# A change to a kernel

A Trainium2 kernel in Tile for eight cores. Each change is traced through the code before it is run; then its result is given, and at the end why.

## The inputs

From the reference program:

~~~python
kernel_name = 'mk_xattn_ffn_d1_seqx_r4_e6dd6f'
~~~

The reference program's inputs, by name, type and shape, before any split over the cores:

~~~text
x: bfloat16 [32, 128, 512]
ctx_2048: bfloat16 [32, 128, 512]
mask_Bx1xSxS_fk0: bfloat16 [32, 1, 128, 128]
L0_xattn_Wq: bfloat16 [512, 512]
L0_xattn_Wk: bfloat16 [512, 512]
L0_xattn_Wv: bfloat16 [512, 512]
L0_xattn_Wo: bfloat16 [512, 512]
L0_xattn_gate: bfloat16 [1, 32, 1, 1]
L0_ffn_router_w: bfloat16 [8, 512]
L0_ffn_w1: bfloat16 [8, 704, 512]
L0_ffn_w2: bfloat16 [8, 512, 352]
~~~

## The kernel

This version passes the check below. Parts that the changes do not touch are left out, as marked.

~~~python
import numpy as np
import ml_dtypes
from contextlib import ExitStack
from concourse import mybir
import concourse.bass as bass
from concourse.replica_groups import get_cc_xor_peer_info
BF = mybir.dt.bfloat16
F32 = mybir.dt.float32
F16 = mybir.dt.float16
ACT = mybir.ActivationFunctionType
ALU = mybir.AluOpType
AX = mybir.AxisListType
ENG = mybir.EngineType
NBLK = 11
NT = 2
T0 = 1
GROUP = [list(range(8))]
ALLC = ("core_a", "core_b", "hbm")
MT = [(0, 128), (128, 128), (256, 96)]
def input_shard_spec():
    return {
        "x": (ALLC, None, None),
        "ctx_2048": (ALLC, None, None),
        "mask_Bx1xSxS_fk0": (ALLC, None, None, None),
        "L0_ffn_w1": (ALLC, None, None),
        "L0_ffn_w2": (ALLC, None, None),
    }
def _consts():
# ... lines 29 to 34 left out
    ident = np.eye(128, dtype=np.float32)
# ... lines 36 to 44 left out
def kernel(tc, ins, outs):
    nc = tc.nc
    x, ctx, mask = ins["x"], ins["ctx_2048"], ins["mask_Bx1xSxS_fk0"]
# ... lines 48 to 53 left out
    with ExitStack() as es:
        P1 = es.enter_context(tc.sbuf_pool(name="const", bufs=1))
        W3 = es.enter_context(tc.sbuf_pool(name="work3", bufs=3))
        ea = ExitStack()
        PA = ea.enter_context(tc.sbuf_pool(name="attn", bufs=1))
        WK = ea.enter_context(tc.sbuf_pool(name="work", bufs=2))
        WT = ea.enter_context(tc.sbuf_pool(name="workt", bufs=3))
        ew = ExitStack()
        PSU = es.enter_context(tc.psum_pool(name="psu", bufs=6))
        PSO = es.enter_context(tc.psum_pool(name="pso", bufs=2))
        def sc():
            return PSU.tile([128, 512], F32, name="sc", tag="u")
        def pm():
            return PSU.tile([128, 512], F32, name="pm", tag="u")
        def pmb():
            return PSU.tile([128, 1024], BF, name="pmb", tag="u")
        xs = PA.tile([128, 4, 512], BF, name="xs")
        cs = PA.tile([128, 4, 512], BF, name="cs")
        wq = PA.tile([128, 4, 512], BF, name="wq")
        wk = PA.tile([128, 4, 512], BF, name="wk")
        wv = PA.tile([128, 4, 512], BF, name="wv")
        wo = PA.tile([128, 4, 512], BF, name="wo")
        ident = P1.tile([128, 128], BF, name="ident")
        gt = PA.tile([128, 32], BF, name="gt")
        rope = PA.tile([128, 4, 16], F32, name="rope")
        ms = PA.tile([128, 4, 128], BF, name="ms")
        PW = ew.enter_context(tc.sbuf_pool(name="wts", bufs=1))
        w1 = PW.tile([128, 6, 512], BF, name="w1")
        w2 = PW.tile([128, 4, 352], BF, name="w2")
        w1d, w2d = ins["L0_ffn_w1"], ins["L0_ffn_w2"]
        wr = lambda n: ins[n].rearrange("(k p) n -> p k n", p=128)
        cst = P1.tile([128, 321], BF, name="cst")
        tri, iota, tri8 = cst[:, 0:128], cst[:, 128:256], cst[:, 256:320]
        tokid = P1.tile([128, NT], F16, name="tokid")
        sel = P1.tile([8, 8, 128], BF, name="sel")
        ones = P1.tile([128, 128], BF, name="ones")
        rw = PW.tile([8, 512], BF, name="rw")
        gts = PA.tile([128, 32], F32, name="gts")
        nc.scalar.preload_act_table_set("exp_and_others")
        ld = nc.sync.dma_start
        ld(xs[:, 0, :], x[0, :, :])
        ld(ident[:], ident_d[:])
        ld(cs[:, 0, :], ctx[0, :, :])
        ld(wk[:], wr("L0_xattn_Wk"))
        ld(wq[:], wr("L0_xattn_Wq"))
        ld(rope[:].rearrange("p a b -> p (a b)"), rope_d[:])
        ld(wv[:], wr("L0_xattn_Wv"))
        ld(xs[:, 1, :], x[1, :, :])
        for g in range(2):
            for m, (o, n) in enumerate(MT):
                ld(w1[:n, g * 3 + m, :], w1d[0, g * 352 + o : g * 352 + o + n, :])
        ld(cs[:, 1, :], ctx[1, :, :])
# ... lines 106 to 115 left out
        NB = 3
        QA, KA, AKA, VA, AVA = [], [], [], [], []
        nhalf = P1.tile([128, 4], F32, name="nhalf")
        nc.gpsimd.memset(nhalf[:], -0.5)
        nc.gpsimd.memset(ones[:], 1.0)
        for i in range(NB):
            if i < 2:
                eng = (nc.vector, nc.gpsimd)[i]
                q = PA.tile([128, 32, 32], BF, name=f"qa{i}")
                k = PA.tile([128, 32, 32], BF, name=f"ka{i}")
                ak = PA.tile([128, 32, 32], BF, name=f"aka{i}")
# ... lines 127 to 131 left out
            v = PA.tile([128, 32, 17], BF, name=f"va{i}")
            nc.gpsimd.memset(v[:, :, 16:17], 1.0)
            av = PA.tile([128, 32, 17], BF, name=f"ava{i}")
            nc.gpsimd.memset(av[:, :, 16:17], 1.0)
            VA.append(v); AVA.append(av)
        x2 = P1.tile([128, 4, 512], F32, name="x2")
        OH = P1.tile([128, 2, 4, 8], BF, name="OH")
        OM = P1.tile([128, 4, 8], BF, name="OM")
        CW = P1.tile([128, 4, 2], F32, name="CW")
        SL = P1.tile([128, 2, NT], mybir.dt.uint32, name="SL")
        h2T3 = P1.tile([128, 4, 128], BF, name="h2T3")
        cwT = P1.tile([8, 128], BF, name="cwT")
        h2d = nc.dram_tensor("h2d", [NT * 128, 512], BF)
        yd = nc.dram_tensor("yd", [NBLK * 128, 512], BF)
        negM = PA.tile([128, 4], F32, name="negM")
        mk = PA.tile([128, 4], BF, name="mk")
        rcs = PA.tile([128, 4, 4, 2, 8], F32, name="rcs")
        def rstd(mv, n):
            v = WK.tile([128, n], F32, name=f"rv{n}")
            y = WK.tile([128, n], F32, name=f"ry{n}")
            nc.gpsimd.tensor_scalar(v[:], mv[:, :, 1], 1e-5, None, ALU.add)
            nc.gpsimd.tensor_tensor(y[:], v[:], nhalf[:, 0:n], ALU.pow)
            return y
        def stats(mv, i, src):
            st = WK.tile([128, 6], F32, name="st")
            nc.vector.bn_stats(st[:], src)
            nc.vector.bn_aggr(mv[:, i, :], st[:])
        def norm(dst, src, mv, rs, i):
            nc.vector.tensor_scalar(dst, src, mv[:, i, 0:1], rs[:, i : i + 1], ALU.subtract, ALU.mult)
        def transpose4(dst, src, eng):
            pt = pmb()
            for k in range(4):
                nc.tensor.transpose(pt[:, k * 128 : k * 128 + 128], src[:, k * 128 : k * 128 + 128], ident[:])
            v = pt[:, :512].rearrange("p (k t) -> p k t", k=4)
            if eng == "act":
                nc.scalar.copy(dst, v)
            else:
                nc.vector.tensor_copy(dst, v)
        def proj(xT, w):
            p = pm()
            for k in range(4):
                nc.tensor.matmul(p[:], xT[:, k, :], w[:, k, :], start=(k == 0), stop=(k == 3))
            return p
        def transposeG(dst, src, g0, g1, eng):
            pt = pmb()
            for g in range(g0, g1):
                nc.tensor.transpose(pt[:, (g - g0) * 128 : (g - g0) * 128 + 128], src[:, g * 4 : g * 4 + 4, :].rearrange("p a b -> p (a b)"), ident[:])
            v = pt[:, : (g1 - g0) * 128].rearrange("p (g t) -> p g t", t=128)
            if eng == "act":
                nc.scalar.copy(dst, v)
            else:
                nc.vector.tensor_copy(dst, v)
        def rope_mul(p, c, s):
            qs = WK.tile([128, 32, 16], BF, name="qs")
            nc.scalar.copy(qs[:].rearrange("p h d -> p (h d)"), p[:])
            t1 = WK.tile([128, 32, 16], BF, name="t1")
            t2 = WK.tile([128, 32, 16], BF, name="t2")
            for hf in range(2):
                nc.gpsimd.tensor_tensor(
                    t2[:, :, hf * 8 : hf * 8 + 8], qs[:, :, (1 - hf) * 8 : (1 - hf) * 8 + 8],
                    rope[:, s : s + 1, hf * 8 : hf * 8 + 8].broadcast_to([128, 32, 8]), ALU.mult)
            nc.gpsimd.tensor_tensor(t1[:], qs[:], rope[:, c : c + 1, :].broadcast_to([128, 32, 16]), ALU.mult)
            return t1, t2
        def masks():
            pt = pmb()
            for b in range(4):
                nc.tensor.transpose(pt[:, b * 128 : b * 128 + 128], ms[:, b, :], ident[:])
            nc.vector.tensor_reduce(mk[:], pt[:, :512].rearrange("p (b q) -> p b q", b=4), AX.X, ALU.max)
            nc.vector.tensor_reduce(negM[:], ms[:], AX.X, ALU.max)
            nc.vector.tensor_scalar(negM[:], negM[:], -1.0, None, ALU.mult)
        state = {}
        hs = PA.tile([128, 4, 512], BF, name="hs")
        def ln1(b):
            yield [f"x{b}"], "D.7 G.7", []
            mv = WK.tile([128, 1, 2], F32, name="mv1")
            stats(mv, 0, xs[:, b, :])
            rs = rstd(mv, 1)
            yield [], "D.32", [f"hs{b}"]
            norm(hs[:, b, :], xs[:, b, :], mv, rs, 0)
        def front(b):
            i = b % NB
            fe, FE = ("act", "A.5") if b < 2 else ("dve", "D.35")
            f8, F8 = ("act", "A.95") if b < 2 else ("dve", "D.6")
            yield [f"c{b}", f"fa{b - 2}", f"fb{b - 3}", f"bk{b - 3}"], "P.27 " + FE, []
            Q, K, AK = QA[b % 2], KA[b % 2], AKA[b % 2]
            hT = WK.tile([128, 4, 128], BF, name="hT")
            cT = WK.tile([128, 4, 128], BF, name="cT")
            KT = WT.tile([128, 2, 8, 128], BF, name="KT")
            QT = WK.tile([128, 8, 128], BF, name="QT")
            QT2 = WT.tile([128, 8, 128], BF, name="QT2")
            state[b] = (KT, QT, QT2)
            transpose4(cT[:], cs[:, b, :], fe)
            yield ["wk"], "P1.05 A.48", []
            p = proj(cT, wk)
            nc.scalar.copy(AK[:, :, 0:16], p[:].rearrange("p (h d) -> p h d", d=16))
            yield [f"hs{b}"], "P.27 A.48", []
            transpose4(hT[:], hs[:, b, :], "act")
            yield ["wq", "rope"], "P1.05 A.48 G2.4", [f"tq{b}"]
            p = proj(hT, wq)
            tq = rope_mul(p, 0, 1)
            yield [], "P.53 " + F8, [f"kt1{b}"]
            transposeG(KT[:, 1, :, :], AK, 0, 8, f8)
            yield [], "P1.05 A.48 G2.4", [f"tk{b}"]
            p = proj(hT, wk)
            tk = rope_mul(p, 2, 3)
            yield ["wv"], "P1.05 A.48", []
            p = proj(hT, wv)
            nc.scalar.copy(VA[i][:, :, 0:16], p[:].rearrange("p (h d) -> p h d", d=16))
            yield [f"tq{b}", f"fb{b - 2}"], "D.34 P.53 D.6", [f"qt{b}"]
            nc.vector.tensor_tensor(Q[:, :, 0:16], tq[0][:], tq[1][:], ALU.add)
            transposeG(QT[:], Q, 0, 8, "dve")
            yield ["wv"], "P1.05 A.48", []
            p = proj(cT, wv)
            nc.scalar.copy(AVA[i][:, :, 0:16], p[:].rearrange("p (h d) -> p h d", d=16))
            yield [f"tk{b}", "mk"], "D.45 P.53 " + F8, [f"fa{b}"]
            nc.vector.tensor_tensor(K[:, :, 0:16], tk[0][:], tk[1][:], ALU.add)
            nc.vector.tensor_copy(K[:, :, 16:17], mk[:, b : b + 1].unsqueeze(2).broadcast_to([128, 32, 1]))
            transposeG(KT[:, 0, :, :], K, 0, 8, f8)
        def rowmax(b):
            yield [f"qt{b}", f"kt1{b}"], "P.35 D1.2", []
            Q = QA[b % 2]
            KT, QT, QT2 = state[b]
            m = WK.tile([128, 8, 4], F32, name="m")
            def smax(j2):
                ts = [sc(), sc()]
                for g in range(8):
                    for dj in range(2):
                        j = j2 + dj
                        nc.tensor.matmul(ts[dj][:, g * 64 : g * 64 + 64], QT[32 * j : 32 * j + 16, g, :],
                                         KT[32 * j : 32 * j + 16, 1, g, 0:64], start=True, stop=True, skip_group_check=True)
                for dj in range(2):
                    nc.vector.tensor_reduce(m[:, :, j2 + dj], ts[dj][:].rearrange("p (a k) -> p a k", a=8), AX.X, ALU.max)
            smax(0)
            yield [], "P.35 D1.6", [f"m0{b}"]
            smax(2)
            nc.vector.tensor_scalar(Q[:, :, 17], m[:].rearrange("p g j -> p (g j)"), -1.0, -60.0, ALU.mult, ALU.add)
            yield [f"m0{b}"], "P.53 D.6", [f"q0{b}", f"q1{b}", f"fb{b}"]
            transposeG(QT2[:], Q, 0, 8, "dve")
        atts = {}
        def back(b):
            yield [f"q0{b}", f"fa{b}", f"bk{b - 1}"], "", []
            i = b % NB
            KT, QT, QT2 = state[b]
            att = WK.tile([128, 512], BF, name="att")
            atts[b] = att
            def scores(u, s):
                ts = [sc(), sc()]
                qq = QT2
                g4, j2 = (u // 2) * 4, (u % 2) * 2
                for a in range(4):
                    for k in range(2):
                        j = j2 + k
                        g = g4 + a
                        c = a * 128
                        nc.tensor.matmul(ts[k][:, c : c + 128], KT[32 * j : 32 * j + 32, s, g, :],
                                         qq[32 * j : 32 * j + 32, g, :], start=True, stop=True, skip_group_check=True)
                ps = []
                for k in range(2):
                    pT = W3.tile([128, 4, 128], BF, name="pT", bufs=4)
                    nc.scalar.activation(pT[:].rearrange("p a k -> p (a k)"), ts[k][:], ACT.Exp,
                                         bias=(negM[:, b : b + 1] if s == 0 else 0.0))
                    ps.append(pT)
                return ps
            def av(O, u, s, ps):
                vv = (VA, AVA)[s][i]
                g4, j2 = (u // 2) * 4, (u % 2) * 2
                for k in range(2):
                    for a in range(4):
                        nc.tensor.matmul(O[:, s, a * 2 + k, :], ps[k][:, a, :], vv[:, (g4 + a) * 4 + j2 + k, :],
                                         start=True, stop=True, skip_group_check=True)
            def finish(O, u):
                g4, j2 = (u // 2) * 4, (u % 2) * 2
                rc = rcs[:, b, u, :, :]
                nc.vector.reciprocal(rc, O[:, :, :, 16])
                rv = rc[:, 1, :].rearrange("p (a k) -> p a k", k=2)
                nc.vector.tensor_tensor(rv, rv, gts[:].rearrange("p (g j) -> p g j", j=4)[:, g4 : g4 + 4, j2 : j2 + 2], ALU.mult)
                o1 = WK.tile([128, 2, 8, 16], F32, name="o1")
                nc.vector.tensor_tensor(o1[:], O[:, :, :, 0:16], rc.unsqueeze(3).broadcast_to([128, 2, 8, 16]), ALU.mult)
                ov_ = att[:].rearrange("p (g j d) -> p g j d", j=4, d=16)[:, g4 : g4 + 4, j2 : j2 + 2, :]
                of = o1[:].rearrange("p s (a k) d -> p s a k d", k=2)
                nc.gpsimd.tensor_tensor(ov_, of[:, 0], of[:, 1], ALU.add)
            units = [(u, s) for u in range(4) for s in range(2)]
            Os, ps = {}, {}
            for n in range(9):
                if n < 8:
                    u, s = units[n]
                    yield [f"q{u // 2}{b}", f"fa{b}", f"bk{b - 1}"], "P.27 A.97", [f"p{b}{n}"]
                    ps[n] = scores(u, s)
                if n > 0:
                    u, s = units[n - 1]
                    g = [f"o{b}"] if n == 8 else []
                    yield [f"p{b}{n - 1}"], "P.24" + (" D.17 D.15 D.4 G.42" if s else ""), g + ([f"bk{b}"] if n == 8 else [])
                    if s == 0:
                        Ot = PSO.tile([128, 512], F32, name="O")
                        Os[u] = Ot[:, :272].rearrange("p (s h d) -> p s h d", s=2, d=17)
                    av(Os[u], u, s, ps[n - 1])
                    if s == 1:
                        finish(Os[u], u)
        def tail(b):
            yield [f"o{b}"], "P.27 A.48", []
            aT = WK.tile([128, 4, 128], BF, name="aT")
            transpose4(aT[:], atts[b], "act")
            yield ["wo"], "P1.05 D.6 D.75 D.15 G.7", [f"r{b}"]
            p = proj(aT, wo)
            nc.vector.tensor_tensor(x2[:, b, :], p[:], xs[:, b, :], ALU.add)
            mv = WK.tile([128, 1, 2], F32, name="mv1")
            stats(mv, 0, x2[:, b, :])
            rs = rstd(mv, 1)
            yield [f"r{b}"], "D.46", [f"h{b}"]
            h2 = WK.tile([128, 512], BF, name="h2")
            norm(h2[:], x2[:, b, :], mv, rs, 0)
            yield [f"h{b}"], "P.27 A.48", []
            sp, ti = T0 <= b < T0 + NT, b - T0
            h2T = h2T3
            if sp:
                nc.sync.dma_start(h2d[ti * 128 : ti * 128 + 128, :], h2[:])
                h2T = WK.tile([128, 4, 128], BF, name="h2T")
            transpose4(h2T[:], h2, "act")
            yield ["rT"], "P.13 D.2 D.2 D.2 A.2", [f"e{b}"]
            p = pm()
            for k in range(4):
                nc.tensor.matmul(p[:, :8], h2T[:, k, :], rT[:, k, :], start=(k == 0), stop=(k == 3))
            lg = WK.tile([128, 8], F32, name="lg")
            nc.vector.tensor_copy(lg[:], p[:, :8])
            tp = WK.tile([128, 8], F32, name="tp")
            nc.vector.max(tp[:], lg[:])
            mi = WK.tile([128, 8], mybir.dt.uint32, name="mi")
            nc.vector.max_index(mi[:], tp[:], lg[:])
            mf = WK.tile([128, 2, 1], F32, name="mf")
            nc.vector.tensor_copy(mf[:, :, 0], mi[:, 0:2])
            dl = WK.tile([128, 1], F32, name="dl")
            nc.vector.tensor_tensor(dl[:], tp[:, 1:2], tp[:, 0:1], ALU.subtract)
            ex = WK.tile([128, 1], F32, name="ex")
            nc.scalar.activation(ex[:], dl[:], ACT.Exp)
            yield [f"e{b}"], "D.25 D.2 D.2 D.2", [f"tl{b}"] if sp else []
            nc.vector.tensor_tensor(OH[:, :, b, :], iota[:, 0:8].unsqueeze(1).broadcast_to([128, 2, 8]), mf[:].broadcast_to([128, 2, 8]), ALU.is_equal)
            if sp:
                nc.vector.tensor_tensor(OM[:, b, :], OH[:, 0, b, :], OH[:, 1, b, :], ALU.add)
            yield [f"e{b}"], "D.25 D.2", [] if sp else [f"tl{b}"]
            nc.vector.tensor_scalar(dl[:], ex[:], 1.0, None, ALU.add)
            nc.vector.reciprocal(CW[:, b, 0:1], dl[:])
            nc.vector.tensor_tensor(CW[:, b, 1:2], ex[:], CW[:, b, 0:1], ALU.mult)
            if not sp:
                cf = WK.tile([128, 8], F32, name="cf")
                cw = WK.tile([128, 8], BF, name="cw")
                nc.vector.tensor_scalar(cf[:], OH[:, 0, b, :], CW[:, b, 0:1], None, ALU.mult)
                nc.vector.scalar_tensor_tensor(cw[:], OH[:, 1, b, :], CW[:, b, 1:2], cf[:], ALU.mult, ALU.add)
                pt = pmb()
                nc.tensor.transpose(pt[:8, :128], cw[:], ident[:])
                nc.vector.tensor_copy(cwT[:], pt[:8, :128])
        tok = dict.fromkeys("x0 x1 x2 x3 c0 c1 c2 c3 wk wq wv wo rope w1 w2 ms gt rw ev".split(), 0)
        for b in range(-4, 0):
            for n in ("fa", "fb", "bk"):
                tok[f"{n}{b}"] = 0
        def run(*streams):
            todo = []
            for si, (g, n, t0, d) in enumerate(streams):
                todo += [(t0 + d * (k + 0.5) / n, si) for k in range(n)]
            todo = [si for _, si in sorted(todo)]
            head = [next(st[0]) for st in streams]
            while todo:
                for k, si in enumerate(todo):
                    if head[si] is None or all(n in tok for n in head[si][0]):
                        break
                todo.pop(k)
                if head[si] is not None:
                    for g in head[si][2]:
                        tok[g] = 0
                    head[si] = next(streams[si][0], None)
            assert all(h is None for h in head)
        mine = PW.tile([128, 4352], BF, name="mine")
        every = P1.tile([128, 8, 4352], BF, name="every")
        rT = PA.tile([128, 4, 8], BF, name="rT")
        def weights():
# ... lines 406 to 424 left out
            yield ["rw"], "P.1 D.1", ["rT"]
            with tc.collective(replica_groups=GROUP, shared_outs=[every[:]], sems=1) as cc:
                (recv,) = cc.sems
                cc.remote_dma_broadcast_einops(every[:], mine[:], remote_sem=recv, repeat="R p f -> S p R f")
                cc.wait_inc(recv, 16, acquire=[every[:]])
            pt = pmb()
            for k in range(4):
                nc.tensor.transpose(pt[:, k * 8 : k * 8 + 8], rw[:, k * 128 : k * 128 + 128], ident[:8, :8])
            nc.vector.tensor_copy(rT[:].rearrange("p k e -> p (k e)"), pt[:, :32])
        def misc():
            yield ["ms"], "P.27 D.6 D.6 D.1", ["mk"]
            masks()
            yield ["gt"], "A.12", []
            nc.scalar.activation(gts[:], gt[:], ACT.Tanh)
            for t in range(NT):
                nc.vector.tensor_scalar(tokid[:, t : t + 1], cst[:, 320:321], 128.0 * t, None, ALU.add)
        ov = xs
        I32, U32 = mybir.dt.int32, mybir.dt.uint32
        regs, idx = {}, {}
        def dispatch():
            yield [f"tl{T0 + t}" for t in range(NT)], "P.2", []
            p = pm()
            for t in range(NT):
                nc.tensor.matmul(p[:, t * 8 : t * 8 + 8], tri, OM[:, T0 + t, :], start=True, stop=(t == 0), skip_group_check=True)
                for u in range(t):
                    nc.tensor.matmul(p[:, t * 8 : t * 8 + 8], ones[:], OM[:, T0 + u, :], start=False, stop=(u == t - 1), skip_group_check=True)
            for t in range(NT):
                nc.tensor.matmul(p[:, NT * 8 : NT * 8 + 8], ones[:], OM[:, T0 + t, :], start=(t == 0), stop=(t == NT - 1), skip_group_check=True)
            rt = PM.tile([128, NT * 8 + 8], F32, name="rt", bufs=1)
            nc.vector.tensor_copy(rt[:], p[:, 0 : NT * 8 + 8])
            rk, tot = rt[:, 0 : NT * 8].rearrange("p (t e) -> p t e", t=NT), rt[:, NT * 8 : NT * 8 + 8]
            nb = PM.tile([128, 1, 8], F32, name="nb", bufs=1)
            nc.vector.tensor_scalar(nb[:, 0, :], tot, 0.5, None, ALU.is_gt)
            g = PM.tile([128, NT, 8], F32, name="g", bufs=1)
            nc.vector.tensor_scalar(g[:], rk, 127.5, None, ALU.is_gt)
            for k in range(1, NT):
                nc.vector.scalar_tensor_tensor(nb[:, 0, :], tot, 128.0 * k + 0.5, nb[:, 0, :], ALU.is_gt, ALU.add)
            bp = PM.tile([128, 2, NT, 8], F32, name="bp", bufs=1)
            for k in range(2, NT):
                nc.vector.scalar_tensor_tensor(g[:], rk, 128.0 * k - 0.5, g[:], ALU.is_gt, ALU.add)
            nc.vector.scalar_tensor_tensor(bp[:, 1, :, :], g[:], -128.0, rk, ALU.mult, ALU.add)
            st8 = PM.tile([128, 8, 8], F32, name="st8", bufs=1)
            nc.vector.tensor_tensor(st8[:], nb[:].broadcast_to([128, 8, 8]), tri8.rearrange("p (a b) -> p a b", a=8), ALU.mult)
            st = PM.tile([128, 1, 8], F32, name="st_", bufs=1)
            nc.vector.tensor_reduce(st[:, 0, :], st8[:], AX.X, ALU.add)
            nc.vector.tensor_tensor(bp[:, 0, :, :], g[:], st[:].broadcast_to([128, NT, 8]), ALU.add)
            pr = PM.tile([128, 2, 2, NT * 8], F32, name="pr", bufs=1)
            for c in range(2):
                nc.vector.tensor_tensor(pr[:, c], bp[:].rearrange("p b t e -> p b (t e)"),
                                        OH[:, c, T0 : T0 + NT, :].rearrange("p t e -> p (t e)").unsqueeze(1).broadcast_to([128, 2, NT * 8]), ALU.mult)
            V = PM.tile([128, 2, 2, NT, 1], F32, name="V", bufs=1)
            nc.vector.tensor_reduce(V[:].rearrange("p c b t o -> p (c b t o)"), pr[:].rearrange("p c b (t e) -> p (c b t) e", e=8), AX.X, ALU.add)
            A = PM.tile([128, 2, NT, 128], F16, name="A", bufs=1)
            B = PM.tile([128, 2, NT, NBLK], F16, name="B", bufs=1)
            for c in range(2):
                nc.vector.tensor_tensor(A[:, c], iota.unsqueeze(1).broadcast_to([128, NT, 128]), V[:, c, 1].broadcast_to([128, NT, 128]), ALU.is_equal)
                nc.vector.tensor_tensor(B[:, c], iota[:, 0:NBLK].unsqueeze(1).broadcast_to([128, NT, NBLK]), V[:, c, 0].broadcast_to([128, NT, NBLK]), ALU.is_equal)
                nc.vector.tensor_tensor(B[:, c], B[:, c], tokid[:].unsqueeze(2).broadcast_to([128, NT, NBLK]), ALU.mult)
            yield [], "P.3 D.2", ["ix"]
            p = pm()
            for c in range(2):
                for t in range(NT):
                    nc.tensor.matmul(p[:, 0:NBLK], A[:, c, t, :], B[:, c, t, :], start=(c + t == 0), stop=(c + t == NT))
            ix = PM.tile([128, NBLK], U32, name="ix", bufs=1)
            nc.vector.tensor_copy(ix[:], p[:, 0:NBLK])
            idx[0] = ix
            en = PM.tile([1, 1, 8], F32, name="en", bufs=1)
            nc.vector.tensor_tensor(en[:, 0, :], st[0:1, 0, :], nb[0:1, 0, :], ALU.add)
            le = PM.tile([1, NBLK, 8], F32, name="le", bufs=1)
            nc.vector.tensor_tensor(le[:], en[:].broadcast_to([1, NBLK, 8]), iota[0:1, 0:NBLK].unsqueeze(2).broadcast_to([1, NBLK, 8]), ALU.is_le)
            eb = PM.tile([1, NBLK], F32, name="eb", bufs=1)
            nc.vector.tensor_reduce(eb[:], le[:], AX.X, ALU.add)
            ei = PM.tile([1, NBLK], I32, name="ei", bufs=1)
            nc.vector.tensor_scalar(ei[:], eb[:], 7.0, None, ALU.min)
            _, rv = nc.values_load_multi_w_load_instructions(
                ei[0:1, :], engines=(ENG.PE,), min_val=0, max_val=7, skip_runtime_bounds_check_because="clamped to 0..7 above")
            regs[0] = rv
            nc.vector.scalar_tensor_tensor(SL[:], V[:, :, 0, :, 0], 128.0, V[:, :, 1, :, 0], ALU.mult, ALU.add)
        def blocks():
            X, XT, G = {}, {}, {}
            def gather(i):
                if i < NBLK:
                    X[i] = PM.tile([128, 512], BF, name="xr", bufs=4)
                    nc.gpsimd.indirect_dma_start(out=X[i][:], out_offset=None, in_=h2d[:, :],
                                                 in_offset=bass.IndirectOffsetOnAxis(ap=idx[0][:, i : i + 1], axis=0))
            def tx(i):
                if i < NBLK:
                    XT[i] = PM.tile([128, 4, 128], BF, name="xT")
                    transpose4(XT[i][:], X[i], "dve")
            yield ["ix"], "", []
            for i in range(4):
                gather(i)
            tx(0)
            for i in range(NBLK + 2):
                yield [], "", ["y"] if i == NBLK + 1 else []
                gather(i + 4)
                tx(i + 1)
                j = i - 2
                if j >= 0:
                    pt = pmb()
                    for m, (o, n) in enumerate(MT):
                        nc.tensor.transpose(pt[:n, m * 128 : m * 128 + 128], G[j][:, o : o + n], ident[:])
                    gT = PM.tile([128, 3, 128], BF, name="gT")
                    nc.vector.tensor_copy(gT[:, 0:2, :], pt[:, 0:256].rearrange("p (m t) -> p m t", m=2))
                    nc.vector.tensor_copy(gT[:96, 2, :], pt[:96, 256:384])
                if i < NBLK:
                    wb = every[:, bass.ds(regs[0][i], 1), :]
                    pg, pu = sc(), sc()
                    for q, p in enumerate((pg, pu)):
                        for k in range(4):
                            o = k * 704 + q * 352
                            nc.tensor.matmul(p[:, :352], XT[i][:, k, :], wb[:, 0, o : o + 352], start=(k == 0), stop=(k == 3))
                    th = PM.tile([128, 352], BF, name="th")
                    nc.scalar.activation(th[:], pg[:, :352], ACT.Tanh, scale=0.5)
                    tg = PM.tile([128, 352], BF, name="tg")
                    nc.vector.scalar_tensor_tensor(tg[:], th[:], 1.0, pg[:, :352], ALU.add, ALU.mult)
                    G[i] = PM.tile([128, 352], BF, name="ga", bufs=3)
                    nc.vector.scalar_tensor_tensor(G[i][:], tg[:], 0.5, pu[:, :352], ALU.mult, ALU.mult)
                if j >= 0:
                    wb = every[:, bass.ds(regs[0][j], 1), :]
                    p = pm()
                    for m, (o, n) in enumerate(MT):
                        nc.tensor.matmul(p[:], gT[:n, m, :], wb[:n, 0, 2816 + m * 512 : 2816 + m * 512 + 512], start=(m == 0), stop=(m == 2))
                    y = PM.tile([128, 512], BF, name="y")
                    nc.scalar.copy(y[:], p[:])
                    nc.sync.dma_start(yd[j * 128 : j * 128 + 128, :], y[:])
        def combine(cc, ov, full):
            yield ["y"], "", []
            ys = {}
            for t in range(NT):
                for c in range(2):
                    ys[t, c] = yc = PM.tile([128, 512], BF, name=f"yc{c}")
                    nc.gpsimd.indirect_dma_start(out=yc[:], out_offset=None, in_=yd[:, :],
                                                 in_offset=bass.IndirectOffsetOnAxis(ap=SL[:, c, t : t + 1], axis=0))
            for t in range(NT):
                b = T0 + t
                yield [], "G2.0 D.6 D.6", [f"mo{b}"]
                for c in range(2):
                    o = x2[:, b, :] if c == 0 else ov[:, b, :]
                    nc.vector.scalar_tensor_tensor(o, ys[t, c][:], CW[:, b, c : c + 1], x2[:, b, :], ALU.mult, ALU.add)
                send_chunk(tc, cc, b, full, ov, outv)
        def dense(t, cc, ov, full):
            for e in range(8):
                yield ["ev", f"tl{t}"], "", []
                if e == 0:
                    acts = PM.tile([128, 24, 128], BF, name="acts", bufs=1)
                ew1 = every[:, e, 0:2816].rearrange("p (k c) -> p k c", k=4)
                p = pm()
                nc.tensor.matmul(p[:, :128], sel[:, e, :], cwT[:], start=True, stop=True)
                cb = W3.tile([128, 128], BF, name="cb")
                nc.scalar.copy(cb[:], p[:, :128])
                for m, (o, n) in enumerate(MT):
                    yield [], "", []
                    pg = pm()
                    for q in range(2):
                        for k in range(4):
                            nc.tensor.matmul(pg[:n, q * 128 : q * 128 + 128], ew1[:, k, q * 352 + o : q * 352 + o + n], h2T3[:, k, :],
                                             start=(k == 0), stop=(k == 3), skip_group_check=True)
                    th = W3.tile([128, 128], BF, name="thd")
                    nc.scalar.activation(th[:n, :], pg[:n, 0:128], ACT.Tanh, scale=0.5)
                    tg = W3.tile([128, 128], BF, name="tgd")
                    nc.vector.scalar_tensor_tensor(tg[:n, :], th[:n, :], 1.0, pg[:n, 0:128], ALU.add, ALU.mult)
                    tu = W3.tile([128, 128], BF, name="tud")
                    nc.vector.tensor_tensor(tu[:n, :], tg[:n, :], pg[:n, 128:256], ALU.mult)
                    nc.gpsimd.tensor_tensor(acts[:n, e * 3 + m, :], tu[:n, :], cb[:n, :], ALU.mult)
            yield [], "", []
            p = PSO.tile([128, 512], F32, name="O")
            for e in range(8):
                ew2 = every[:, e, 2816:4352].rearrange("p (m c) -> p m c", m=3)
                for m, (o, n) in enumerate(MT):
                    nc.tensor.matmul(p[:], acts[:n, e * 3 + m, :], ew2[:n, m, :],
                                     start=(e == 0 and m == 0), stop=(e == 7 and m == 2))
            nc.vector.tensor_tensor(ov[:, t, :], p[:], x2[:, t, :], ALU.add)
            send_chunk(tc, cc, t, full, ov, outv)
        run((ln1(0), 2, 0, 0.01), (front(0), 10, 0.02, 0.7), (ln1(1), 2, 0.1, 0.3), (misc(), 2, 0.35, 0.1), (weights(), 8, 0.3, 0.7), (rowmax(0), 3, 0.7, 0.6),
            (front(1), 10, 0.5, 0.8))
        ew.close()
        PM = ea.enter_context(tc.sbuf_pool(name="moe", bufs=2))
        full = nc.dram_tensor("full_d", [4, 8, 128, 512], BF)[:, :, :, :]
        outv = out.rearrange("(r t) p n -> t r p n", r=8)
        with tc.collective(replica_groups=GROUP, shared_outs=[full], sems=4) as cc:
            run((back(0), 18, 1.4, 1), (rowmax(1), 3, 1.4, 0.8), (ln1(2), 2, 1.2, 0.3), (front(2), 10, 1.5, 0.8), (back(1), 18, 2.4, 1), (rowmax(2), 3, 2.4, 0.8),
                (ln1(3), 2, 1.9, 0.3), (front(3), 10, 2.4, 0.9), (tail(0), 7, 2.45, 0.6), (back(2), 18, 3.4, 1), (rowmax(3), 3, 3.3, 0.8), (tail(1), 7, 3.45, 0.5),
                (dense(0, cc, ov, full), 33, 3.3, 1.7), (back(3), 18, 4.3, 1), (tail(2), 7, 4.4, 0.6), (dispatch(), 2, 5.0, 0.1))
            with tc.manual_schedule(engines={ENG.PE, ENG.Activation, ENG.DVE, ENG.Pool}):
                run((tail(3), 7, 0, 0.5), (blocks(), NBLK + 3, 0.03, 1), (combine(cc, ov, full), 3, 1.02, 0.6), (dense(3, cc, ov, full), 33, 1.04, 1))
        ea.close()
def send_chunk(tc, cc, t, full, ov, outv):
    nc = tc.nc
    for arm in tc.SwitchCoreId([ENG.Pool, ENG.SP], n=128):
        r = arm.logical % 8
        if r != 0:
            pi = get_cc_xor_peer_info(arm.logical, r, node_id_4=arm.node_id_4)
            cc.remote_dma(full[t, r, :, :], ov[:, t, :], remote_sem=cc.sems[t], pid=pi.peer_pid,
                          routing_id=pi.peer_routing_id, dma_engine_mask=pi.peer_dma_mask)
        else:
            if t == 0:
                cc.wait_entry_barrier(synchronizes=[full])
            total = 0
            for p in range(1, 8):
                pi = get_cc_xor_peer_info(arm.logical + p, p, node_id_4=arm.node_id_4)
                total += bin(pi.peer_dma_mask).count("1")
            cc.wait_inc(cc.sems[t], total, acquire=[full])
            nc.sync.dma_start(outv[t, 0, :, :], ov[:, t, :])
            nc.sync.dma_start(outv[t, 1:8, :, :], full[t, 1:8, :, :])
~~~

## The check

Each version is built for the chip and then run in the instruction-level simulator with its race detector on. The run must end, and the outputs must be finite and agree with the reference within bounds. A version can fail by a data race, a semaphore race, a deadlock, NaN or inf, wrong values, a read of memory that it has not written, or a refusal by the build. The simulator fills memory that was never written with NaN and refuses most reads of bytes that still belong to an earlier tile. Tile gives a tile its slot at its first write; tiles of one tag take their slots in the order in which the code first writes them, while other ready work may be reordered; a deadlock over slots is found when the kernel is built.

## Change 1, to the kernel above

~~~diff
--- before.py
+++ after.py
@@ -12,6 +12,7 @@
 AX = mybir.AxisListType
 ENG = mybir.EngineType
 NBLK = 11
+SUM_HI, SUM_LO = 1e30, 1e-33
 NT = 2
 T0 = 1
 GROUP = [list(range(8))]
@@ -88,7 +89,7 @@
         sel = P1.tile([8, 8, 128], BF, name="sel")
         ones = P1.tile([128, 128], BF, name="ones")
         rw = PW.tile([8, 512], BF, name="rw")
-        gts = PA.tile([128, 32], F32, name="gts")
+        gts = PA.tile([128, 4, 2, 8], F32, name="gts")
         nc.scalar.preload_act_table_set("exp_and_others")
         ld = nc.sync.dma_start
         ld(xs[:, 0, :], x[0, :, :])
@@ -146,6 +147,8 @@
         negM = PA.tile([128, 4], F32, name="negM")
         mk = PA.tile([128, 4], BF, name="mk")
         rcs = PA.tile([128, 4, 4, 2, 8], F32, name="rcs")
+        fl = PA.tile([128, 4, 2], F32, name="fl")
+        bad = PA.tile([128, 1], F32, name="bad")
         def rstd(mv, n):
             v = WK.tile([128, n], F32, name=f"rv{n}")
             y = WK.tile([128, n], F32, name=f"ry{n}")
@@ -199,6 +202,10 @@
             nc.vector.tensor_reduce(mk[:], pt[:, :512].rearrange("p (b q) -> p b q", b=4), AX.X, ALU.max)
             nc.vector.tensor_reduce(negM[:], ms[:], AX.X, ALU.max)
             nc.vector.tensor_scalar(negM[:], negM[:], -1.0, None, ALU.mult)
+            mn = WK.tile([128, 4], F32, name="mn")
+            nc.vector.tensor_reduce(mn[:], pt[:, :512].rearrange("p (b q) -> p b q", b=4), AX.X, ALU.min)
+            nc.vector.tensor_tensor(mn[:], mk[:], mn[:], ALU.is_gt)
+            nc.vector.tensor_reduce(bad[:], mn[:], AX.X, ALU.add)
         state = {}
         hs = PA.tile([128, 4, 512], BF, name="hs")
         def ln1(b):
@@ -267,13 +274,12 @@
             nc.vector.tensor_scalar(Q[:, :, 17], m[:].rearrange("p g j -> p (g j)"), -1.0, -60.0, ALU.mult, ALU.add)
             yield [f"m0{b}"], "P.53 D.6", [f"q0{b}", f"q1{b}", f"fb{b}"]
             transposeG(QT2[:], Q, 0, 8, "dve")
-        atts = {}
+        att4 = cs
         def back(b):
             yield [f"q0{b}", f"fa{b}", f"bk{b - 1}"], "", []
             i = b % NB
             KT, QT, QT2 = state[b]
-            att = WK.tile([128, 512], BF, name="att")
-            atts[b] = att
+            att = att4[:, b]
             def scores(u, s):
                 ts = [sc(), sc()]
                 qq = QT2
@@ -303,11 +309,11 @@
                 g4, j2 = (u // 2) * 4, (u % 2) * 2
                 rc = rcs[:, b, u, :, :]
                 nc.vector.reciprocal(rc, O[:, :, :, 16])
-                rv = rc[:, 1, :].rearrange("p (a k) -> p a k", k=2)
-                nc.vector.tensor_tensor(rv, rv, gts[:].rearrange("p (g j) -> p g j", j=4)[:, g4 : g4 + 4, j2 : j2 + 2], ALU.mult)
+                rg = WK.tile([128, 2, 8], F32, name="rg")
+                nc.vector.tensor_tensor(rg[:], rc, gts[:, u], ALU.mult)
                 o1 = WK.tile([128, 2, 8, 16], F32, name="o1")
-                nc.vector.tensor_tensor(o1[:], O[:, :, :, 0:16], rc.unsqueeze(3).broadcast_to([128, 2, 8, 16]), ALU.mult)
-                ov_ = att[:].rearrange("p (g j d) -> p g j d", j=4, d=16)[:, g4 : g4 + 4, j2 : j2 + 2, :]
+                nc.vector.tensor_tensor(o1[:], O[:, :, :, 0:16], rg[:].unsqueeze(3).broadcast_to([128, 2, 8, 16]), ALU.mult)
+                ov_ = att.rearrange("p (g j d) -> p g j d", j=4, d=16)[:, g4 : g4 + 4, j2 : j2 + 2, :]
                 of = o1[:].rearrange("p s (a k) d -> p s a k d", k=2)
                 nc.gpsimd.tensor_tensor(ov_, of[:, 0], of[:, 1], ALU.add)
             units = [(u, s) for u in range(4) for s in range(2)]
@@ -327,10 +333,15 @@
                     av(Os[u], u, s, ps[n - 1])
                     if s == 1:
                         finish(Os[u], u)
+            r2 = rcs[:, b].rearrange("p u s h -> p (u s h)")
+            nc.vector.tensor_reduce(fl[:, b, 0:1], r2, AX.X, ALU.max)
+            nc.vector.tensor_reduce(fl[:, b, 1:2], r2, AX.X, ALU.min)
+            nc.vector.scalar_tensor_tensor(bad[:], fl[:, b, 0:1], SUM_HI, bad[:], ALU.is_gt, ALU.add)
+            nc.vector.scalar_tensor_tensor(bad[:], fl[:, b, 1:2], SUM_LO, bad[:], ALU.is_lt, ALU.add)
         def tail(b):
             yield [f"o{b}"], "P.27 A.48", []
             aT = WK.tile([128, 4, 128], BF, name="aT")
-            transpose4(aT[:], atts[b], "act")
+            transpose4(aT[:], att4[:, b], "act")
             yield ["wo"], "P1.05 D.6 D.75 D.15 G.7", [f"r{b}"]
             p = proj(aT, wo)
             nc.vector.tensor_tensor(x2[:, b, :], p[:], xs[:, b, :], ALU.add)
@@ -435,12 +446,18 @@
             yield ["ms"], "P.27 D.6 D.6 D.1", ["mk"]
             masks()
             yield ["gt"], "A.12", []
-            nc.scalar.activation(gts[:], gt[:], ACT.Tanh)
+            nc.gpsimd.memset(gts[:], 1.0)
+            for u in range(4):
+                g4, j2 = (u // 2) * 4, (u % 2) * 2
+                nc.scalar.activation(gts[:, u, 1, :].rearrange("p (a k) -> p a k", k=2),
+                                     gt[:].rearrange("p (g j) -> p g j", j=4)[:, g4 : g4 + 4, j2 : j2 + 2], ACT.Tanh)
             for t in range(NT):
                 nc.vector.tensor_scalar(tokid[:, t : t + 1], cst[:, 320:321], 128.0 * t, None, ALU.add)
         ov = xs
         I32, U32 = mybir.dt.int32, mybir.dt.uint32
         regs, idx = {}, {}
+        onef = P1.tile([128, 1], F32, name="onef")
+        nc.gpsimd.memset(onef[:], 1.0)
         def dispatch():
             yield [f"tl{T0 + t}" for t in range(NT)], "P.2", []
             p = pm()
@@ -485,20 +502,14 @@
             for c in range(2):
                 for t in range(NT):
                     nc.tensor.matmul(p[:, 0:NBLK], A[:, c, t, :], B[:, c, t, :], start=(c + t == 0), stop=(c + t == NT))
-            ix = PM.tile([128, NBLK], U32, name="ix", bufs=1)
-            nc.vector.tensor_copy(ix[:], p[:, 0:NBLK])
-            idx[0] = ix
+            nc.vector.tensor_copy(idx[0][:], p[:, 0:NBLK])
             en = PM.tile([1, 1, 8], F32, name="en", bufs=1)
             nc.vector.tensor_tensor(en[:, 0, :], st[0:1, 0, :], nb[0:1, 0, :], ALU.add)
             le = PM.tile([1, NBLK, 8], F32, name="le", bufs=1)
             nc.vector.tensor_tensor(le[:], en[:].broadcast_to([1, NBLK, 8]), iota[0:1, 0:NBLK].unsqueeze(2).broadcast_to([1, NBLK, 8]), ALU.is_le)
             eb = PM.tile([1, NBLK], F32, name="eb", bufs=1)
             nc.vector.tensor_reduce(eb[:], le[:], AX.X, ALU.add)
-            ei = PM.tile([1, NBLK], I32, name="ei", bufs=1)
             nc.vector.tensor_scalar(ei[:], eb[:], 7.0, None, ALU.min)
-            _, rv = nc.values_load_multi_w_load_instructions(
-                ei[0:1, :], engines=(ENG.PE,), min_val=0, max_val=7, skip_runtime_bounds_check_because="clamped to 0..7 above")
-            regs[0] = rv
             nc.vector.scalar_tensor_tensor(SL[:], V[:, :, 0, :, 0], 128.0, V[:, :, 1, :, 0], ALU.mult, ALU.add)
         def blocks():
             X, XT, G = {}, {}, {}
@@ -548,7 +559,7 @@
                     y = PM.tile([128, 512], BF, name="y")
                     nc.scalar.copy(y[:], p[:])
                     nc.sync.dma_start(yd[j * 128 : j * 128 + 128, :], y[:])
-        def combine(cc, ov, full):
+        def combine():
             yield ["y"], "", []
             ys = {}
             for t in range(NT):
@@ -562,19 +573,17 @@
                 for c in range(2):
                     o = x2[:, b, :] if c == 0 else ov[:, b, :]
                     nc.vector.scalar_tensor_tensor(o, ys[t, c][:], CW[:, b, c : c + 1], x2[:, b, :], ALU.mult, ALU.add)
-                send_chunk(tc, cc, b, full, ov, outv)
-        def dense(t, cc, ov, full):
+                send_chunk(tc, cc, b, b, 0, 512, full, ov, outv)
+        def dense1(t):
             for e in range(8):
                 yield ["ev", f"tl{t}"], "", []
-                if e == 0:
-                    acts = PM.tile([128, 24, 128], BF, name="acts", bufs=1)
                 ew1 = every[:, e, 0:2816].rearrange("p (k c) -> p k c", k=4)
                 p = pm()
                 nc.tensor.matmul(p[:, :128], sel[:, e, :], cwT[:], start=True, stop=True)
                 cb = W3.tile([128, 128], BF, name="cb")
                 nc.scalar.copy(cb[:], p[:, :128])
                 for m, (o, n) in enumerate(MT):
-                    yield [], "", []
+                    yield [], "", [f"ac{t}"] if (e, m) == (7, 2) else []
                     pg = pm()
                     for q in range(2):
                         for k in range(4):
@@ -587,43 +596,137 @@
                     tu = W3.tile([128, 128], BF, name="tud")
                     nc.vector.tensor_tensor(tu[:n, :], tg[:n, :], pg[:n, 128:256], ALU.mult)
                     nc.gpsimd.tensor_tensor(acts[:n, e * 3 + m, :], tu[:n, :], cb[:n, :], ALU.mult)
-            yield [], "", []
-            p = PSO.tile([128, 512], F32, name="O")
-            for e in range(8):
-                ew2 = every[:, e, 2816:4352].rearrange("p (m c) -> p m c", m=3)
-                for m, (o, n) in enumerate(MT):
-                    nc.tensor.matmul(p[:], acts[:n, e * 3 + m, :], ew2[:n, m, :],
-                                     start=(e == 0 and m == 0), stop=(e == 7 and m == 2))
-            nc.vector.tensor_tensor(ov[:, t, :], p[:], x2[:, t, :], ALU.add)
-            send_chunk(tc, cc, t, full, ov, outv)
+        def dense2(t, ch, splits):
+            w = 512 // splits
+            for i in range(splits):
+                yield [f"ac{t}"], "", []
+                p = PSO.tile([128, 512], F32, name="O")
+                for e in range(8):
+                    ew2 = every[:, e, 2816:4352].rearrange("p (m c) -> p m c", m=3)
+                    for m, (o, n) in enumerate(MT):
+                        nc.tensor.matmul(p[:, :w], acts[:n, e * 3 + m, :], ew2[:n, m, i * w : i * w + w],
+                                         start=(e == 0 and m == 0), stop=(e == 7 and m == 2))
+                nc.vector.tensor_tensor(ov[:, t, i * w : i * w + w], p[:, :w], x2[:, t, i * w : i * w + w], ALU.add)
+                send_chunk(tc, cc, ch + i, t, i * w, w, full, ov, outv)
+        def exact(b):
+            Q, K, AK, V, AV = QA[0], KA[0], AKA[0], VA[0], AVA[0]
+            hT = WK.tile([128, 4, 128], BF, name="hT")
+            cT = WK.tile([128, 4, 128], BF, name="cT")
+            KT = WT.tile([128, 2, 8, 128], BF, name="KT")
+            QT = WK.tile([128, 8, 128], BF, name="QT")
+            QT2 = WT.tile([128, 8, 128], BF, name="QT2")
+            cb = WK.tile([128, 512], BF, name="h2")
+            nc.sync.dma_start(cb[:], ctx[b, :, :])
+            transpose4(hT[:], hs[:, b, :], "act")
+            transpose4(cT[:], cb, "act")
+            for dst, c in ((Q, 0), (K, 2)):
+                t1, t2 = rope_mul(proj(hT, wq if c == 0 else wk), c, c + 1)
+                nc.vector.tensor_tensor(dst[:, :, 0:16], t1[:], t2[:], ALU.add)
+            for dst, xT, w in ((AK, cT, wk), (V, hT, wv), (AV, cT, wv)):
+                p = proj(xT, w)
+                nc.scalar.copy(dst[:, :, 0:16], p[:].rearrange("p (h d) -> p h d", d=16))
+            transposeG(KT[:, 0, :, :], K, 0, 8, "dve")
+            transposeG(KT[:, 1, :, :], AK, 0, 8, "dve")
+            transposeG(QT[:], Q, 0, 8, "dve")
+            m = WK.tile([128, 2, 32], F32, name="mx")
+            for s in range(2):
+                for g4 in range(0, 8, 4):
+                    for j in range(4):
+                        t = sc()
+                        tv = t[:].rearrange("p (a k) -> p a k", a=4)
+                        if s == 0:
+                            nc.tensor.matmul(tv, ident[:], ms[:, b : b + 1, :].broadcast_to([128, 4, 128]), start=True, stop=False, skip_group_check=True)
+                        for a in range(4):
+                            nc.tensor.matmul(t[:, a * 128 : a * 128 + 128], QT[32 * j : 32 * j + 16, g4 + a, :], KT[32 * j : 32 * j + 16, s, g4 + a, :],
+                                             start=(s == 1), stop=True, skip_group_check=True)
+                        nc.vector.tensor_reduce(m[:, s].rearrange("p (g j) -> p g j", j=4)[:, g4 : g4 + 4, j], tv, AX.X, ALU.max)
+            nc.vector.tensor_scalar(m[:], m[:], -1.0, None, ALU.mult)
+            pc = WK.tile([128, 2, 32], BF, name="pc")
+            for i in range(3):
+                nc.vector.tensor_copy(pc[:], m[:])
+                nc.vector.tensor_tensor(m[:], m[:], pc[:], ALU.subtract)
+                for s in range(2):
+                    nc.vector.tensor_copy(Q[:, :, 16 + 3 * s + i], pc[:, s, :])
+            transposeG(QT2[:], Q, 0, 8, "dve")
+            for u in range(4):
+                g4, j2 = (u // 2) * 4, (u % 2) * 2
+                Ot = PSO.tile([128, 512], F32, name="O")
+                O = Ot[:, :272].rearrange("p (s h d) -> p s h d", s=2, d=17)
+                for s in range(2):
+                    for k in range(2):
+                        j = j2 + k
+                        t = sc()
+                        if s == 0:
+                            nc.tensor.matmul(t[:].rearrange("p (a k) -> p a k", a=4), ms[:, b, :], ident[:].unsqueeze(1).broadcast_to([128, 4, 128]),
+                                             start=True, stop=False, skip_group_check=True)
+                        for a in range(4):
+                            nc.tensor.matmul(t[:, a * 128 : a * 128 + 128], KT[32 * j : 32 * j + 32, s, g4 + a, :], QT2[32 * j : 32 * j + 32, g4 + a, :],
+                                             start=(s == 1), stop=True, skip_group_check=True)
+                        pT = W3.tile([128, 4, 128], BF, name="pT", bufs=4)
+                        nc.scalar.activation(pT[:].rearrange("p a k -> p (a k)"), t[:], ACT.Exp)
+                        for a in range(4):
+                            nc.tensor.matmul(O[:, s, a * 2 + k, :], pT[:, a, :], (V, AV)[s][:, (g4 + a) * 4 + j, :], start=True, stop=True, skip_group_check=True)
+                rg = WK.tile([128, 2, 8], F32, name="rg")
+                nc.vector.reciprocal(rg[:], O[:, :, :, 16])
+                nc.vector.tensor_tensor(rg[:], rg[:], gts[:, u], ALU.mult)
+                o1 = WK.tile([128, 2, 8, 16], F32, name="o1")
+                nc.vector.tensor_tensor(o1[:], O[:, :, :, 0:16], rg[:].unsqueeze(3).broadcast_to([128, 2, 8, 16]), ALU.mult)
+                ov_ = att4[:, b].rearrange("p (g j d) -> p g j d", j=4, d=16)[:, g4 : g4 + 4, j2 : j2 + 2, :]
+                of = o1[:].rearrange("p s (a k) d -> p s a k d", k=2)
+                nc.gpsimd.tensor_tensor(ov_, of[:, 0], of[:, 1], ALU.add)
+        def fallback():
+            p = pm()
+            nc.tensor.matmul(p[0:1, 0:1], bad[:], onef[:], start=True, stop=True)
+            bi = PM.tile([1, 1], I32, name="bi", bufs=1)
+            nc.vector.tensor_copy(bi[:], p[0:1, 0:1])
+            flag = nc.values_load(bi[0:1, 0:1], engines=(ENG.PE, ENG.Activation, ENG.DVE, ENG.Pool, ENG.SP), min_val=0, max_val=65535,
+                                  skip_runtime_bounds_check_because="a count of at most 128 * 12 rows")
+            with tc.If(flag > 0):
+                for z in (QA[0], KA[0], AKA[0]):
+                    nc.vector.memset(z[:].rearrange("p a b -> p (a b)").bitcast(F32), 0.0)
+                nc.vector.memset(KA[0][:, :, 16:19], 1.0)
+                nc.vector.memset(AKA[0][:, :, 19:22], 1.0)
+                for b in range(4):
+                    exact(b)
+                for g in [tail(b) for b in range(3)] + [dense1(0), dispatch()]:
+                    for _ in g:
+                        pass
         run((ln1(0), 2, 0, 0.01), (front(0), 10, 0.02, 0.7), (ln1(1), 2, 0.1, 0.3), (misc(), 2, 0.35, 0.1), (weights(), 8, 0.3, 0.7), (rowmax(0), 3, 0.7, 0.6),
             (front(1), 10, 0.5, 0.8))
         ew.close()
         PM = ea.enter_context(tc.sbuf_pool(name="moe", bufs=2))
+        acts = PM.tile([128, 24, 128], BF, name="acts", bufs=1)
+        idx[0] = PM.tile([128, NBLK], U32, name="ix", bufs=1)
+        ei = PM.tile([1, NBLK], I32, name="ei", bufs=1)
         full = nc.dram_tensor("full_d", [4, 8, 128, 512], BF)[:, :, :, :]
         outv = out.rearrange("(r t) p n -> t r p n", r=8)
-        with tc.collective(replica_groups=GROUP, shared_outs=[full], sems=4) as cc:
+        with tc.collective(replica_groups=GROUP, shared_outs=[full], sems=5) as cc:
             run((back(0), 18, 1.4, 1), (rowmax(1), 3, 1.4, 0.8), (ln1(2), 2, 1.2, 0.3), (front(2), 10, 1.5, 0.8), (back(1), 18, 2.4, 1), (rowmax(2), 3, 2.4, 0.8),
                 (ln1(3), 2, 1.9, 0.3), (front(3), 10, 2.4, 0.9), (tail(0), 7, 2.45, 0.6), (back(2), 18, 3.4, 1), (rowmax(3), 3, 3.3, 0.8), (tail(1), 7, 3.45, 0.5),
-                (dense(0, cc, ov, full), 33, 3.3, 1.7), (back(3), 18, 4.3, 1), (tail(2), 7, 4.4, 0.6), (dispatch(), 2, 5.0, 0.1))
+                (dense1(0), 32, 3.3, 1.7), (back(3), 18, 4.3, 1), (tail(2), 7, 4.4, 0.6), (dispatch(), 2, 5.0, 0.1))
+            fallback()
             with tc.manual_schedule(engines={ENG.PE, ENG.Activation, ENG.DVE, ENG.Pool}):
-                run((tail(3), 7, 0, 0.5), (blocks(), NBLK + 3, 0.03, 1), (combine(cc, ov, full), 3, 1.02, 0.6), (dense(3, cc, ov, full), 33, 1.04, 1))
+                _, regs[0] = nc.values_load_multi_w_load_instructions(
+                    ei[0:1, :], engines=(ENG.PE,), min_val=0, max_val=7, skip_runtime_bounds_check_because="clamped to 0..7")
+                run((tail(3), 7, -0.01, 0.5), (blocks(), NBLK + 3, -0.03, 1), (dense2(0, 0, 1), 1, 0.001, 0.001), (combine(), 3, 1.02, 0.6), (dense1(3), 32, 1.04, 1))
+                run((dense2(3, 3, 2), 2, 0, 1))
         ea.close()
-def send_chunk(tc, cc, t, full, ov, outv):
+def send_chunk(tc, cc, ch, t, c0, w, full, ov, outv):
     nc = tc.nc
+    cols = slice(c0, c0 + w)
     for arm in tc.SwitchCoreId([ENG.Pool, ENG.SP], n=128):
         r = arm.logical % 8
         if r != 0:
             pi = get_cc_xor_peer_info(arm.logical, r, node_id_4=arm.node_id_4)
-            cc.remote_dma(full[t, r, :, :], ov[:, t, :], remote_sem=cc.sems[t], pid=pi.peer_pid,
+            cc.remote_dma(full[t, r, :, cols], ov[:, t, cols], remote_sem=cc.sems[ch], pid=pi.peer_pid,
                           routing_id=pi.peer_routing_id, dma_engine_mask=pi.peer_dma_mask)
         else:
-            if t == 0:
+            if ch == 0:
                 cc.wait_entry_barrier(synchronizes=[full])
             total = 0
             for p in range(1, 8):
                 pi = get_cc_xor_peer_info(arm.logical + p, p, node_id_4=arm.node_id_4)
                 total += bin(pi.peer_dma_mask).count("1")
-            cc.wait_inc(cc.sems[t], total, acquire=[full])
-            nc.sync.dma_start(outv[t, 0, :, :], ov[:, t, :])
-            nc.sync.dma_start(outv[t, 1:8, :, :], full[t, 1:8, :, :])
+            cc.wait_inc(cc.sems[ch], total, acquire=[full])
+            nc.sync.dma_start(outv[t, 0, :, cols], ov[:, t, cols])
+            nc.sync.dma_start(outv[t, 1:8, :, cols], full[t, 1:8, :, cols])
~~~

### Trace

1. The hunks in order.
 - Constants `SUM_HI, SUM_LO` appear.
 - `gts` becomes [128,4,2,8] F32.
 - `fl` and `bad` are new PA tiles.
 - `masks()` writes `mn` and `bad`.
 - `att4 = cs` replaces the WK tag `att`.
 - `finish` uses a new WK tile `rg` and no longer overwrites `rcs`.
 - `back` ends with two reduces and two updates of `bad`.
 - `misc` fills `gts` in four slices.
 - `onef` is new in P1.
 - `dispatch` writes shared `idx[0]` and `ei`, and its register load moves out.
 - `dense` splits into `dense1` and `dense2`.
 - `exact` and `fallback` are new.
 - The collective takes 5 semaphores, and `send_chunk` takes a channel and a column range.

2. `gts`. Pool memsets all of it to 1.0, then ACT writes `gts[:, u, 1, :]`, viewed as [128,4,2], from `gt` groups `g4:g4+4` and `j2:j2+2`. For u=0 that is groups 0..3, j 0..1. For u=3 it is groups 4..7, j 2..3. The index h is a*2+k, the same as in `O[:, s, a * 2 + k, :]`. `rg = rc * gts[:, u]` is [128,2,8] on both sides. Half s=0 is multiplied by 1 and s=1 by tanh, as before. The overlap of memset and ACT write is one tile's write-after-write, which Tile orders. The values agree.

3. Does `att4 = cs` destroy context that is still needed? `cs[:, b, :]` is read once, by `transpose4(cT[:], cs[:, b, :], fe)` in the first body of `front(b)`. `finish` of `back(b)` writes `att4[:, b]` only past `fa{b}`, the token on the last stage of `front(b)`, so the read is traced first and the write waits for it. `tail(b)` reads `att4[:, b]` after `o{b}`. `exact` needs the context again, and it loads `ctx[b]` by DMA into `cb`. Nothing reads a clobbered context.

4. The flag. `mn` is the minimum over queries from the same `pt` that gave `mk`. `tensor_tensor(mn, mk, mn, is_gt)` works on two SBUF [128,4] operands, and its sum of at most 4 goes to `bad` before any `back`. In `back`, `r2 = rcs[:, b]` covers u=0..3, all written by the four `finish` calls traced earlier in the generator. Since `rc` is not gated in place now, it holds plain positive reciprocals, so `min < 1e-33` is not triggered by a negative tanh. For s=1, ordinary sums lie near e^-60, about 1e-26, so reciprocals near 1e26 are under 1e30. Whether the mask is constant over queries is not printed, so the block may or may not run. Both cases have to be right.

5. `fallback` head. `matmul(p[0:1,0:1], bad, onef)` is fp32 [128,1] by [128,1] and sums partitions into one PSUM word. The language text has matmul load fp32 weights itself. `onef` is memset at definition. `bi` gets an int32 copy, and the count is at most 128*12=1536, below 65535. `values_load` names all five engines, and the block uses PE, ACT, DVE, Pool and SP.

6. `exact` operands. `z` is 32*32 bf16, or 512 F32 words, zeroed. K columns 16..18 and AK columns 19..21 become 1. For s=0, Q columns 16..18 carry three bf16 parts of -max. For s=1 they are 19..21. Under s=0, K columns 19..21 are zero, and under s=1, AK columns 16..18 are zero, so each shift meets its own side only. The first `QT` is taken with rows `32*j:32*j+16` only. In the second head pass b=1, Q columns 16..21 hold old values, but that range is not used until they are rewritten.
 The mask product is `ident.T @ ms`, giving [q,(a k)]. In the other orientation, `ms[:, b, :]` as lhsT with a broadcast ident gives [k,(a q)]. Both are 512 columns, one bank. `start=True, stop=False` clears and sets the whole bank, then the slices with `start=(s==1)`, that is False for s=0, add. That follows the PSUM rule in the Trainium skill: a non-first matmul adds where the bit is set.
 For s=1 each slice starts fresh on disjoint columns with nothing accumulated afterwards. Clearing bits leaves data, so earlier slices survive.

7. Different row tiles in one bank? In each `t`, the slices share one j. The mask matmul occupies all four row groups, so it shares row group j with the slices that follow. The Trainium skill's collision statement is for different row tiles, which cannot overlap here in that sense. Bank `O` receives K=128 matmuls only.

8. Redone work inside the block: `tail` for 0..2, `dense1(0)` and `dispatch`. `tail` needs `xs` as the residual. Does an earlier `ov` write, with `ov = xs`, spoil it? Formerly `dense(0)` wrote `ov[:,0]` in the second run. Now only `dense2` and `combine` write `ov`, both after `fallback()`. `cwT` and `h2T3` come from `tail(0)`, and `tail(3)` is outside the block and later, so `dense1(0)` reads token block 0. Tiles `rt`, `nb`, `V` and others with bufs=1 are allocated twice. The first set's last reader, the `SL` update, is traced before the block. `acts`, `ix` and `ei` are single tiles made before the run.

9. Tokens and counts. `dense1` yields 8*(1+3)=32, matching 32. `ac0` is granted at (7,2) before `dense2(0,0,1)`, and `ac3` before the last run. `back` has 1+1+14+1=17 yields against 18 entries. The spare entry meets a `None` head and is popped.
 In the manual run the keys are 0.0015 for `dense2(0)`, 0.0057 for `blocks`, and 0.0257 for `tail(3)`, so `dense2(0)` comes first. It reads `acts`, which `dense1(3)` rewrites only from 1.04 on. PE's register load precedes it and waits for `ei` from DVE work already traced. The last `blocks` key is about 0.93, so `dense1(3)` follows `blocks` on every in-order engine. For gather slots, `gather(i+4)` takes the slot of `X[i]`, whose transposes were traced in the trip before. No cycle appears.

10. Channels. `dense2(0)` uses ch 0, `combine` uses b=1,2 so ch 1,2, and `dense2(3,3,2)` uses ch 3 and 4. That makes five, matching `sems=5`, with one use each. Could an increment of one half satisfy the other's wait? No, the halves have different semaphores. `total` counts engine masks per message and each channel has one message per peer, so it stands. `wait_entry_barrier` sits at ch 0, which is traced first of all sends. Only core 0 of the group waits for the channels' increments, so core 0's SP stalling before the `yd` stores blocks no peer. The second half's DVE write `ov[:, 3, 256:512]` is disjoint from the first half's send. Output columns 0..255 and 256..511 cover row block 3.

11. Space. `att` frees 2*1024 bytes. `rg`, `mn`, `mx` and `pc` cost 2*(64+32+256+128)=960 bytes with padding, and `gts`, `fl`, `bad` and `onef` add a few hundred. The sum shrinks. `acts` was already in PM. PSUM tags are unchanged.

12. Weighing. No fault was found in data, order or counts. `_consts` and `weights` are partly unseen and do not carry the change. The riskiest new access is the reuse of `cs` for attention output, closed by `yield [f"q0{b}", f"fa{b}", ...]` in `back` together with the DMA reload in `exact`. The remaining doubt is the large conditional block, whose tile slots the builder must settle. The forecast is a pass.

Verdict before the run: it passes the check (chance of passing: 77 in 100).

### Result

The version passed the check.

## Why change 1 passed

A near version was refused by the build:

~~~text
ValueError: Not enough space for pool "moe" with 26.875 kb per partition, max_allocated=0 in MemoryType.SB. There was 25.03125 kb per partition left
Pool allocated at kernel.py:752
~~~

From that version to this one:

~~~diff
--- before.py
+++ after.py
@@ -275,5 +275,5 @@
             yield [f"m0{b}"], "P.53 D.6", [f"q0{b}", f"q1{b}", f"fb{b}"]
             transposeG(QT2[:], Q, 0, 8, "dve")
-        att4 = PA.tile([128, 4, 512], BF, name="att4")
+        att4 = cs
         def back(b):
             yield [f"q0{b}", f"fa{b}", f"bk{b - 1}"], "", []
@@ -616,6 +616,8 @@
             QT = WK.tile([128, 8, 128], BF, name="QT")
             QT2 = WT.tile([128, 8, 128], BF, name="QT2")
+            cb = WK.tile([128, 512], BF, name="h2")
+            nc.sync.dma_start(cb[:], ctx[b, :, :])
             transpose4(hT[:], hs[:, b, :], "act")
-            transpose4(cT[:], cs[:, b, :], "act")
+            transpose4(cT[:], cb, "act")
             for dst, c in ((Q, 0), (K, 2)):
                 t1, t2 = rope_mul(proj(hT, wq if c == 0 else wk), c, c + 1)
~~~

The easiest break is memory. Near version: `att4 = PA.tile([128, 4, 512], BF, name="att4")` costs 4*512*2 = 4096 bytes per partition. Its message shows `moe` needing 26.875 KiB with 25.03125 left: short by 1.84375 KiB, or 1888 bytes. `att4 = cs` removes those 4096 bytes, so 2208 bytes should be spare, if nothing else differs. The reload tile reuses the name `h2` with the same shape and dtype in `WK`, so by the tag rule it shares slots and adds nothing.

The alias then overwrites the context. That is safe on the normal path because `front(b)` reads `cs[:, b, :]` in its first body, while the writes in `finish` are emitted behind `fa{b}`, granted at that generator's last stage; Tile orders the earlier read before the write. On the fallback path `exact(b)` would find attention output there. `nc.sync.dma_start(cb[:], ctx[b, :, :])` followed by `transpose4(cT[:], cb, "act")` restores the operand. Aliasing without the reload was not run, and nothing printed shows whether the fallback block was taken.

The deciding rule, that a pool must fit in the space left in its partition, comes from the message.

The trace in hindsight. The forecast was right. Step 3 decided it: the last context read comes before the `att4` write, and `exact` reloads. Step 11 also holds: 2048 bytes freed, 960 plus 224 spent, a shrink of 864; the uncounted `bi` takes 32, leaving 832. It did not say how tight the space was: working back from the message, about 1376 bytes were spare before the change, so a separate 4096-byte tile could not fit. The counts of 17 and 32 yields, 12 flags per row and the keys 0.0015, 0.0057 and 0.0257 recount correctly. Step 7's row-tile argument is an inference, and a simulator pass does not settle it for the chip. The pass settles that the builder accepts the conditional block.

To carry over. When a change keeps an intermediate for all blocks in a nearly full pool, add the bytes; if it aliases an input tile instead, find every later reader of that input, rare branches included, and the line that reloads it.
